# A change to a kernel

A Trainium2 kernel in Tile for eight cores. Each change is traced through the code before it is run; then its result is given, and at the end why.

## The inputs

From the reference program:

~~~python
kernel_name = 'mk_prb_d1_jaxref_r4_c28868'
~~~

The reference program's inputs, by name, type and shape, before any split over the cores:

~~~text
L0_attn_x: bfloat16 [4, 512, 512]
L0_attn_Wq: bfloat16 [512, 512]
L0_attn_bq: bfloat16 [512]
L0_attn_Wk: bfloat16 [512, 512]
L0_attn_bk: bfloat16 [512]
L0_attn_Wv: bfloat16 [512, 512]
L0_attn_bv: bfloat16 [512]
L0_attn_Wo: bfloat16 [512, 512]
L0_attn_bo: bfloat16 [512]
L0_ffn_gate_cp: bfloat16 [8134]
L0_ffn_up_cp: bfloat16 [8134]
L0_ffn_down_cp: bfloat16 [8134]
~~~

## The kernel

This version passes the check below.

~~~python
import numpy as np
import ml_dtypes
import concourse.bass as bass
from concourse import mybir
from concourse.libnrt import ArmIdentity, get_dma_mask_from_physical
BF = mybir.dt.bfloat16
F32 = mybir.dt.float32
I32 = mybir.dt.int32
AF = mybir.ActivationFunctionType
OP = mybir.AluOpType
ET = mybir.EngineType
AX = mybir.AxisListType
NCTRL = 8134
NB, BQ, NTAP = 52, 20, 6
KR = BQ * NTAP
XW = 1024
PADL = 16
SAFE = 60.0
QS = float(1.0 / np.sqrt(32.0))
GROUPS = [list(range(8))]
UNITS = {4: (0, 0, 4), 5: (0, 4, 8), 6: (1, 0, 4), 7: (1, 4, 6), 8: (1, 6, 8)}
NARM = 128
KOFF = [0, 512, 896, 1152]
def input_shard_spec():
    return {
        "L0_attn_x": (("core_b", "hbm"), None, None),
        "L0_attn_Wq": (None, "core_a"),
        "L0_attn_Wk": (None, "core_a"),
        "L0_attn_Wv": (None, "core_a"),
        "L0_attn_Wo": ("core_a", None),
        "L0_attn_bq": ("core_a",),
        "L0_attn_bk": ("core_a",),
        "L0_attn_bv": ("core_a",),
    }
def _xq(ql):
    return (ql // 140) * 139 + ql % 140
def _spline_tables():
    n = 2048 * 512
    t = np.linspace(0.0, NCTRL - 1.0, n, dtype=np.float64)
    i = np.clip(np.floor(t).astype(np.int64), 0, NCTRL - 2)
    f = (t - i).astype(np.float32).astype(np.float64)
    f2, f3 = f * f, f * f * f
    co = np.stack([0.5 * (-f + 2 * f2 - f3), 0.5 * (2 - 5 * f2 + 3 * f3),
                   0.5 * (f + 4 * f2 - 3 * f3), 0.5 * (-f2 + f3)])
    idx = np.stack([np.clip(i + k, 0, NCTRL - 1) for k in (-1, 0, 1, 2)])
    nt = np.zeros((8, BQ, NTAP, NB, 128), np.float64)
    base = []
    ql = np.arange(1024)
    x = _xq(ql)
    pp = np.arange(128)
    for c in range(8):
        s = (1024 * c + ql)[:, None] * 128 + pp[None, :]
        ix = idx[:, s] - x[None, :, None]
        lo = int(ix.min())
        assert ix.max() - lo < NTAP, (c, lo, ix.max())
        base.append(lo)
        for k in range(4):
            np.add.at(nt, (c, (ql % BQ)[:, None], ix[k] - lo, (ql // BQ)[:, None], pp[None, :]), co[k][s])
    assert min(base) + PADL >= 0
    assert max(base) + NTAP + XW <= NCTRL + PADL
    return nt.reshape(8, KR, NB * 128).astype(ml_dtypes.bfloat16), base
SLOPE = 2.0 ** (-0.5 * (np.arange(16) + 1))
def _attn_tables():
    out = np.zeros((8, 128, 40), np.float32)
    for c in range(8):
        half = c // 4
        for g in range(2):
            for qt in range(4):
                for h in range(4):
                    out[c, :, g * 16 + qt * 4 + h] = SLOPE[half * 8 + g * 4 + h] * (384 - 128 * qt)
        out[c, :, 32] = 1.0 / 16 if half else 1.0
        for h in range(4):
            out[c, 32 * h, 36 + h] = 1.0
    return out
def _bf(a):
    return np.asarray(a, np.float32).astype(ml_dtypes.bfloat16)
def _shift_tables():
    out = np.zeros((8, 128, 2, 512), ml_dtypes.bfloat16)
    q = np.arange(512)
    for c in range(8):
        for g in range(2):
            for h in range(4):
                sl = SLOPE[c // 4 * 8 + g * 4 + h]
                hi = _bf(sl)
                lo = _bf(sl - np.float32(hi))
                o = out[c, 32 * h:32 * h + 32, g]
                o[0] = _bf(-sl * (q - 511.0))
                for r in range(1, 16):
                    o[r] = _bf((q % 128) // 8 == r - 1)
                o[16] = o[18] = hi
                o[17] = o[19] = lo
    return out
def _aug_tables():
    out = np.zeros((32, 4, 2, 128), np.float32)
    k = np.arange(128)
    out[0] = 1.0
    for r in range(1, 16):
        out[r, :, 0, :] = np.where(k >= 8 * r, -30000.0, 0.0)
    for kt in range(4):
        out[16:18, kt] = 128.0 * kt - 512.0
        out[18:20, kt] = k + 1.0
    return np.tile(_bf(out), (4, 1, 1, 1))
def _const_tables():
    out = np.zeros((128, 128 + BQ * 2 + 128 + 32), np.float32)
    out[:, 0:128] = np.eye(128)
    for r in range(KR):
        out[r, 128 + r // NTAP] = 1.0
        out[r, 128 + BQ + r // NTAP] = 0.5
    out[:, 168:296] = 1.0
    a = np.arange(128)
    out[:, 296:328] = a[:, None] // 32 == np.arange(32)[None, :] % 4
    return _bf(out)
def kernel(tc, ins, outs):
    nc = tc.nc
    x_d = ins["L0_attn_x"]
    wq_d, wk_d, wv_d, wo_d = (ins["L0_attn_W" + s] for s in "qkvo")
    bq_d, bk_d, bv_d, bo_d = (ins["L0_attn_b" + s] for s in "qkvo")
    cps = [ins["L0_ffn_%s_cp" % s] for s in ("gate", "up", "down")]
    out_d = outs[0].rearrange("b s d -> (b s) d")
    nt_np, base = _spline_tables()
    NTD = nc.inline_tensor(nt_np, name="spline_nt")
    ATD = nc.inline_tensor(_attn_tables(), name="attn_tab")
    STD = nc.inline_tensor(_shift_tables(), name="shift_tab")
    GTD = nc.inline_tensor(_aug_tables(), name="aug_tab")
    CTD = nc.inline_tensor(_const_tables(), name="const_tab")
    for c in range(8):
        assert (c * 65066 + 883) // 64 == base[c] + PADL
    sb = tc.sbuf_pool(name="sb", bufs=1)
    psF = tc.psum_pool(name="psF", bufs=2)
    psC = tc.psum_pool(name="psC", bufs=2)
    dr = tc.tile_pool(name="dr", bufs=1, space=bass.MemoryType.DRAM)
    wk = tc.sbuf_pool(name="wkp", bufs=3)
    with sb as sb, psF as psF, psC as psC, dr as dr, wk as wkp, tc.manual_schedule():
        phase = {}
        def open_banks(bufs):
            if phase:
                phase["cm"].__exit__(None, None, None)
            phase["cm"] = tc.psum_pool(name="psA%d" % len(phase), bufs=bufs)
            phase["pool"] = phase["cm"].__enter__()
            phase[len(phase)] = None
        def bank1(name):
            return phase["pool"].tile([128, 512], F32, name=name, tag="A")
        def bank4(name):
            return phase["pool"].tile([128, 4, 512], F32, name=name, tag="A")
        def bankF(name):
            return psF.tile([128, 512], F32, name=name, tag="F")
        def bankC(name):
            return psC.tile([128, 512], F32, name=name, tag="C")
        cpad = dr.tile([2 * PADL + 3 * NCTRL], BF, name="cpad")
        def cpd(w):
            return dict(out=cpad[PADL + w * NCTRL:PADL + (w + 1) * NCTRL].rearrange("(a b) -> a b", a=14), in_=cps[w][:].rearrange("(a b) -> a b", a=14))
        warm = sb.tile([128, 512], BF, name="warm")
        nc.vector.memset(warm[:], 0.0)
        x_sb = sb.tile([128, 4, 512], BF, name="x_sb")
        xr = x_d[0].rearrange("(t p) f -> p t f", p=128)
        wsb = {}
        for nm_, d in (("q", wq_d), ("k", wk_d), ("v", wv_d)):
            wsb[nm_] = sb.tile([128, 4, 256], BF, name="w" + nm_)
        actw = sb.tile([128, 2], F32, name="actw")
        eps = sb.tile([128, 1], F32, name="eps")
        nc.vector.memset(eps[:], 1e-5)
        for t in range(4):
            (nc.scalar if t % 2 else nc.sync).dma_start(out=x_sb[:, t, :], in_=xr[:, t, :])
        nc.scalar.activation(actw[:, 0:1], warm[:, 0:1], AF.Sqrt)
        for w in range(3):
            nc.gpsimd.dma_start(**cpd(w))
        ends, pads = cpad[0:PADL], cps[0][0:PADL]
        nc.scalar.dma_start(out=bass.AP(tensor=ends.tensor, offset=ends.offset, ap=[[PADL + 3 * NCTRL, 2], [1, PADL]]),
                            in_=bass.AP(tensor=pads.tensor, offset=pads.offset, ap=[[0, 2], [1, PADL]]))
        ct = sb.tile([128, 328], BF, name="ct")
        nc.sync.dma_start(out=ct[:], in_=CTD[:])
        ident, rmask, rmaskh, ones = ct[:, 0:128], ct[0:KR, 128:148], ct[0:KR, 148:168], ct[:, 168:296]
        hsel = ct[:, 296:328]
        pid = nc.sync.partition_id()
        bqk = sb.tile([128, 4], BF, name="bqk")
        nc.scalar.dma_start(out=wsb["q"][:], in_=wq_d[:].rearrange("(c p) n -> p c n", p=128))
        cpx = sb.tile([KR, 3, XW], BF, name="cpx")
        off = nc.sync.snap((pid * 65066 + 883) // 64)
        nt = sb.tile([KR, NB, 128], BF, name="nt")
        def ntload(a, b):
            nc.sync.dma_start(out=nt[:, a:b, :].rearrange("p a b -> p (a b)"),
                              in_=NTD[bass.ds(pid, 1), :, a * 128:b * 128].rearrange("a p f -> (a p) f"))
        nc.sync.dma_start(out=wsb["k"][:], in_=wk_d[:].rearrange("(c p) n -> p c n", p=128))
        ntload(0, 16)
        nc.sync.dma_start(out=bqk[:, 0:2], in_=bq_d[:].rearrange("(g p) -> p g", p=128))
        nc.sync.dma_start(out=bqk[:, 2:4], in_=bk_d[:].rearrange("(g p) -> p g", p=128))
        srcw = cpad[bass.ds(off, 2 * NCTRL + XW)]
        for w in range(3):
            nc.sync.dma_start(out=cpx[:, w, :], in_=bass.AP(tensor=srcw.tensor, offset=srcw.offset + w * NCTRL, ap=[[0, BQ], [1, NTAP], [1, XW]]))
        ntload(16, 32)
        nc.sync.dma_start(out=wsb["v"][:], in_=wv_d[:].rearrange("(c p) n -> p c n", p=128))
        ntload(32, 52)
        at = sb.tile([128, 40], F32, name="at")
        nc.sync.dma_start(out=at[:], in_=ATD[bass.ds(pid, 1), :, :].rearrange("a p f -> (a p) f"))
        nm = sb.tile([128, 2, 512], BF, name="nm")
        nc.sync.dma_start(out=nm[:], in_=STD[bass.ds(pid, 1), :, :, :].rearrange("a p g f -> (a p) g f"))
        aug = sb.tile([128, 4, 2, 128], BF, name="aug")
        nc.sync.dma_start(out=aug[:], in_=GTD[:])
        bvb = sb.tile([128, 256], BF, name="bvb")
        nc.sync.dma_start(out=bvb[:], in_=bv_d[:].unsqueeze(0).to_broadcast([128, 256]))
        bob = sb.tile([128, 512], BF, name="bob")
        nc.sync.dma_start(out=bob[:], in_=bo_d[:].unsqueeze(0).to_broadcast([128, 512]))
        wo = sb.tile([128, 2, 512], BF, name="wo")
        nc.sync.dma_start(out=wo[:], in_=wo_d[:].rearrange("(g p) n -> p g n", p=128))
        pidv = nc.vector.partition_id()
        halfv = pidv // 4
        def warmup(n):
            wp = bankC("wp")
            for _ in range(n):
                nc.tensor.matmul(wp[:], lhsT=warm[:, 0:128], rhs=warm[:], start=True, stop=True)
        gu = [sb.tile([128, 2, 2, 4, 128], BF, name="gu%d" % i) for i in range(1, 4)]
        dw = sb.tile([128, 8, 512], BF, name="dw")
        rb = [sb.tile([128, 512], BF, name="rb%d" % i) for i in range(2)]
        ob = [[sb.tile([128, k, 256], BF, name="ob%d%d" % (i, k)) for k in (3, 4)] for i in range(4)]
        warmup(8)
        arms = {a.logical: a for a in (ArmIdentity(k, n=NARM) for k in range(NARM))}
        def mask(a, b):
            return get_dma_mask_from_physical(a.pa.phys, b.pa.phys)
        def bits(m):
            return bin(m).count("1")
        def send(arm, peer, dst, src, sem):
            cc.remote_dma(dst, src, remote_sem=sem, pid=peer.pa.pnc, routing_id=peer.pa.rid, dma_engine_mask=mask(arm, peer))
        bqf = sb.tile([128, 4], F32, name="bqf")
        st = sb.tile([128, 4, 6], F32, name="st")
        mv = sb.tile([128, 4, 2], F32, name="mv")
        ve = sb.tile([128, 4], F32, name="ve")
        rs = sb.tile([128, 4], F32, name="rs")
        xn = sb.tile([128, 4, 512], BF, name="xn")
        xnT = sb.tile([128, 4, 512], BF, name="xnT")
        def stats(t):
            nc.vector.bn_stats(st[:, t, :], x_sb[:, t, :])
        def aggr(t):
            nc.vector.bn_aggr(mv[:, t, :], st[:, t, :])
        def rstd(t):
            nc.scalar.activation(ve[:, t:t + 1], mv[:, t, 1:2], AF.Sqrt, bias=eps[:])
        def recs(t):
            nc.vector.reciprocal(rs[:, t:t + 1], ve[:, t:t + 1])
        def norm(t):
            nc.vector.tensor_scalar(xn[:, t, :], x_sb[:, t, :], mv[:, t, 0:1], rs[:, t:t + 1], op0=OP.subtract, op1=OP.mult)
        stats(0)
        aggr(0)
        rstd(0)
        stats(1)
        recs(0)
        norm(0)
        aggr(1)
        rstd(1)
        stats(2)
        recs(1)
        norm(1)
        aggr(2)
        rstd(2)
        stats(3)
        recs(2)
        norm(2)
        aggr(3)
        rstd(3)
        nc.vector.tensor_scalar(bqf[:, 0:2], bqk[:, 0:2], QS, None, op0=OP.mult)
        nc.vector.tensor_copy(bqf[:, 2:4], bqk[:, 2:4])
        recs(3)
        norm(3)
        def xpose(t):
            tp = psF.tile([128, 4, 128], BF, name="tp", tag="F")
            for c in range(4):
                nc.tensor.transpose(tp[:, c, :], xn[:, t, c * 128:(c + 1) * 128], ident)
            nc.scalar.copy(xnT[:, :, t * 128:(t + 1) * 128], tp[:])
        cc_cm = tc.collective(replica_groups=GROUPS, shared_outs=[t[:] for t in gu + [dw] + rb] + [o[:] for p in ob for o in p], sems=14)
        cc = cc_cm.__enter__()
        wt = sb.tile([128, 512], F32, name="wt")
        nc.gpsimd.iota(wt[:], pattern=[[1, 512]], base=-511, channel_multiplier=0, allow_small_or_imprecise_dtypes=True)
        nc.gpsimd.affine_select(wt[:, 384:512], wt[:, 384:512], pattern=[[-1, 128]], compare_op=OP.is_ge, fill=-3e7, base=0, channel_multiplier=1)
        qT = sb.tile([128, 2, 512], BF, name="qT")
        kT = sb.tile([128, 2, 512], BF, name="kT")
        v = sb.tile([128, 4, 256], BF, name="v")
        R = sb.tile([KR, NB, 3, BQ], BF, name="R")
        wgu = sb.tile([128, 2, 2, 4, 128], BF, name="wgu")
        wd8 = sb.tile([128, 2, 4, 512], BF, name="wd8")
        M = sb.tile([128, 2, 4, 4], F32, name="M")
        Mt = sb.tile([128, 4, 4, 32], BF, name="Mt")
        P = [sb.tile([128, 4, 1280], BF, name="P%d" % g) for g in range(2)]
        ctx = sb.tile([128, 2, 2, 2, 128], BF, name="ctx")
        pq = []
        def qq(t):
            if t == 0:
                pq.extend(bankC("pq") for _ in range(2))
            for g in range(2):
                for c in range(4):
                    nc.tensor.matmul(pq[g][:, t * 128:(t + 1) * 128], lhsT=wsb["q"][:, c, g * 128:(g + 1) * 128], rhs=xnT[:, c, t * 128:(t + 1) * 128],
                                     start=c == 0, stop=c == 3)
            if t == 3:
                for g in range(2):
                    nc.scalar.activation(qT[:, g, :], pq[g][:], AF.Identity, bias=bqf[:, g:g + 1], scale=QS)
        def kk(g):
            pk = bankF("pk")
            for c in range(4):
                nc.tensor.matmul(pk[:], lhsT=wsb["k"][:, c, g * 128:(g + 1) * 128], rhs=xnT[:, c, :], start=c == 0, stop=c == 3)
            nc.scalar.activation(kT[:, g, :], pk[:], AF.Identity, bias=bqf[:, 2 + g:3 + g])
        pvs = {}
        def vv(t):
            t2, tt = t // 2, t % 2
            if tt == 0:
                pvs[t2] = psC.tile([128, 2, 256], F32, name="pv", tag="C")
            for c in range(4):
                nc.tensor.matmul(pvs[t2][:, tt, :], lhsT=xnT[:, c, t * 128:(t + 1) * 128], rhs=wsb["v"][:, c, :], start=c == 0, stop=c == 3)
        def vev(t2):
            nc.vector.tensor_tensor(v[:, t2 * 2:t2 * 2 + 2, :], pvs[t2][:], bvb[:].unsqueeze(1).to_broadcast([128, 2, 256]), op=OP.add)
        def masks(w):
            m = rmaskh if w == 2 else rmask
            i0 = cpx[:, w, 0:973]
            i0 = bass.AP(tensor=i0.tensor, offset=i0.offset, ap=[list(i0.ap[0]), [139, 7], [20, 7], [1, 20]])
            nc.vector.tensor_tensor(R[:, 0:49, w, :].rearrange("p (g b) q -> p g b q", g=7), i0,
                                    m.unsqueeze(1).unsqueeze(1).to_broadcast([KR, 7, 7, BQ]), op=OP.mult)
            nc.vector.tensor_tensor(R[:, 49:51, w, :], cpx[:, w, 973:1013].rearrange("p (b q) -> p b q", b=2),
                                    m.unsqueeze(1).to_broadcast([KR, 2, BQ]), op=OP.mult)
            nc.vector.tensor_tensor(R[:, 51, w, 0:4], cpx[:, w, 1013:1017], m[:, 0:4], op=OP.mult)
        spl = {}
        def spline(bk):
            ps = spl[bk] = (bankF if bk == 4 else bank1)("ps")[:, 0:480].rearrange("p (w q) -> p w q", w=3)
            nq = 160 if bk < 6 else 64
            for b8 in range(8):
                b = bk * 8 + b8
                if b >= NB:
                    break
                m = min(BQ, nq - b8 * BQ)
                nc.tensor.matmul(ps[:, :, b8 * BQ:b8 * BQ + m], lhsT=nt[:, b, :], rhs=R[:, b, :, 0:m], start=True, stop=True)
        def splineg(bk, act):
            nq = 160 if bk < 6 else 64
            o0, no = bk * 40, nq // 4
            lo = o0
            while lo < o0 + no:
                hi = min(o0 + no, (lo // 128 + 1) * 128)
                dst, src = wgu[:, lo // 128, :, :, lo % 128:lo % 128 + hi - lo], spl[bk][:, 0:2, (lo - o0) * 4:(hi - o0) * 4].rearrange("p w (o c) -> p w c o", c=4)
                (nc.scalar.copy if act else nc.vector.tensor_copy)(dst, src)
                lo = hi
        def splined(bk):
            nq = 160 if bk < 6 else 64
            dst = wd8[:, :, 0, :].rearrange("p h (i o) -> p h i o", i=8)[:, :, :, bk * 10:bk * 10 + nq // 16]
            src = spl[bk][:, 2, 0:nq].rearrange("p (o h i) -> p h i o", h=2, i=8)
            nc.scalar.copy(dst, src)
        def smax(g, qt):
            kw = (qt + 1) * 128
            s2 = bank4("s2")
            for h in range(4):
                r = slice(32 * h, 32 * h + 32)
                nc.tensor.matmul(s2[:, h, 0:kw], lhsT=qT[r, g, qt * 128:qt * 128 + 128], rhs=kT[r, g, 0:kw], start=True, stop=True)
            for h in range(4):
                full = wkp.tile([128, 512], F32, name="full")
                nc.vector.scalar_tensor_tensor(full[:, 0:kw], wt[:, 512 - kw:512], float(SLOPE[g * 4 + h]), s2[:, h, 0:kw], op0=OP.mult, op1=OP.add)
                nc.vector.reduce_max(M[:, g, qt, h:h + 1], full[:, 0:kw], axis=AX.X)
        def nmx(g):
            nc.vector.memset(Mt[:], 0.0)
            nc.vector.tensor_tensor(Mt[:, :, :, 0], at[:, g * 16:g * 16 + 16].rearrange("p (a b) -> p a b", a=4), M[:, g], op=OP.subtract)
            tp = phase["pool"].tile([128, 4, 1024], BF, name="tpm", tag="A")[:, :, 0:128]
            for qt in range(4):
                nc.tensor.transpose(tp[:, qt, :], Mt[:, qt].rearrange("p a b -> p (a b)"), ident)
            for h in range(4):
                r = slice(32 * h, 32 * h + 1)
                nc.vector.tensor_copy(nm[r, g, :].rearrange("p (a b) -> p a b", a=4), tp[r])
        def sexp(g, kt):
            n = 512 - kt * 128
            s1 = bank4("s1")
            for h in range(4):
                r = slice(32 * h, 32 * h + 32)
                nc.tensor.matmul(s1[:, h, 0:n], lhsT=kT[r, g, kt * 128:kt * 128 + 128], rhs=qT[r, g, kt * 128:512], start=True, stop=False)
            for h in range(4):
                r = slice(32 * h, 32 * h + 32)
                nc.tensor.matmul(s1[:, h, 0:128], lhsT=aug[r, kt, 0, :], rhs=nm[r, g, kt * 128:kt * 128 + 128], start=False, stop=kt == 3)
            if kt < 3:
                for h in range(4):
                    r = slice(32 * h, 32 * h + 32)
                    nc.tensor.matmul(s1[:, h, 128:n], lhsT=aug[r, kt, 1, :], rhs=nm[r, g, kt * 128 + 128:512], start=False, stop=True)
            nc.scalar.activation(P[g][:, :, KOFF[kt]:KOFF[kt] + n], s1[:, :, 0:n], AF.Exp)
            dg = P[g][:, :, KOFF[kt]:KOFF[kt] + 128]
            nc.gpsimd.affine_select(dg, dg, pattern=[[0, 4], [1, 128]], compare_op=OP.is_ge, fill=0.0, base=0, channel_multiplier=-1)
        pcl = {}
        def av(g, kt):
            n = 512 - kt * 128
            if kt == 0:
                pcl[g] = (bankC("pc"), bankC("pl"))
            pc, pl = pcl[g]
            for h in range(4):
                r = slice(32 * h, 32 * h + 32)
                nc.tensor.matmul(pc[r, kt * 128:512], lhsT=v[:, kt, (g * 4 + h) * 32:(g * 4 + h) * 32 + 32], rhs=P[g][:, h, KOFF[kt]:KOFF[kt] + n],
                                 start=kt == 0, stop=kt == 3)
            for h in range(4):
                r = slice(32 * h, 32 * h + 32)
                nc.tensor.matmul(pl[r, kt * 128:512], lhsT=ones[:, 0:32], rhs=P[g][:, h, KOFF[kt]:KOFF[kt] + n], start=kt == 0, stop=kt == 3)
        rds = {}
        def recip(g):
            dt_ = sb.tile([128, 16, 32], F32, name="dt%d" % g)
            nc.vector.transpose(dt_[:].rearrange("p a b -> p (a b)"), pcl[g][1][:])
            rds[g] = dt_
        def recip2(g):
            dt_ = rds[g]
            rf = sb.tile([128, 16], F32, name="rf%d" % g)
            rds[g] = sb.tile([128, 512], F32, name="rd%d" % g)
            nc.vector.reciprocal(rf[:], dt_[:, :, 0])
            nc.vector.tensor_copy(dt_[:], rf[:].unsqueeze(2).to_broadcast([128, 16, 32]))
            nc.vector.transpose(rds[g][:], dt_[:].rearrange("p a b -> p (a b)"))
        def ctxo(g, half):
            po = halfv if half else 1 - halfv
            c = slice(half * 256, half * 256 + 256)
            nc.vector.tensor_tensor(ctx[:, g, :, bass.ds(po, 1), :].rearrange("p s a t -> p s (a t)"), pcl[g][0][:, c].rearrange("p (s t) -> p s t", s=2),
                                    rds[g][:, c].rearrange("p (s t) -> p s t", s=2), op=OP.mult)
        sq = sb.tile([128, 2, 2, 512], BF, name="sq")
        def square(eng, w, g):
            eng.tensor_tensor(sq[:, w, g, :], (qT, kT)[w][:, g, :], (qT, kT)[w][:, g, :], op=OP.mult)
        def norms():
            pn = bankF("pn")
            for i in range(4):
                w, g = i // 2, i % 2
                nc.tensor.matmul(pn[32 * i:32 * i + 32, :], lhsT=hsel, rhs=sq[:, w, g, :], start=True, stop=True)
            return pn
        def nmax(pn):
            mx = sb.tile([128, 1], BF, name="mx")
            nc.vector.reduce_max(mx[:], pn[:], axis=AX.X)
            return mx
        fq = {}
        def flag(pn, mx):
            nc.tensor.matmul(pn[0:1, 0:128], lhsT=mx[:], rhs=ident, start=True, stop=True)
            fq["row"] = sb.tile([1, 128], F32, name="row")
            nc.vector.tensor_copy(fq["row"][:], pn[0:1, 0:128])
        def flag2():
            bnd = sb.tile([1, 1], F32, name="bnd")
            jk = sb.tile([1, 64], F32, name="jk")
            row = fq["row"]
            nc.vector.tensor_tensor_reduce(out=jk[:], in0=row[:, 0:64], in1=row[:, 64:128], scale=1.0, scalar=0.0, op0=OP.mult, op1=OP.max, accum_out=bnd[:])
            fl = sb.tile([1, 1], I32, name="fl")
            nc.vector.tensor_scalar(fl[:], bnd[:], SAFE * SAFE, None, op0=OP.is_gt)
            return fl
        def true_max(fl):
            unsafe = nc.values_load(fl[0:1, 0:1], engines=(ET.PE, ET.DVE))
            with tc.If(unsafe == 1, preferred_fallthrough_block=False):
                for g in range(2):
                    for qt in range(4):
                        smax(g, qt)
                    nmx(g)
        def sendgu():
            for arm in tc.SwitchCoreId([ET.Pool], n=NARM):
                for i in range(1, 4):
                    peer = arms[arm.logical ^ i]
                    send(arm, peer, gu[i - 1][:], wgu[:], cc.sems[i - 1])
                for i in range(1, 4):
                    cc.wait_inc(cc.sems[i - 1], bits(mask(arms[arm.logical ^ i], arm)), acquire=[gu[i - 1][:]])
        v8 = wd8[:].rearrange("p h d (u v f) -> p h d u v f", u=2, v=2)
        def spread(d):
            if d == 1:
                for e in range(2):
                    nc.gpsimd.tensor_copy(v8[:, :, 1, :, e], v8[:, :, 0, :, 1 - e])
            else:
                for e in range(2):
                    nc.gpsimd.tensor_copy(v8[:, :, d, e], v8[:, :, d - 2, 1 - e])
        def senddw():
            inc = cc.remote_dma_broadcast_einops(dw[:], wd8[:].rearrange("p a b f -> p (a b) f"), remote_sem=cc.sems[3], rearrange="R p S f -> S p R f")
            cc.wait_inc(cc.sems[3], inc, acquire=[dw[:]])
        it_sb = sb.tile([128, 2, 8, 2, 128], BF, name="it_sb")
        xo = sb.tile([128, 4, 2, 2, 128], BF, name="xo")
        xb = sb.tile([128, 2, 512], F32, name="xb")
        its = {}
        def ffn(i, w):
            if i < 4:
                ks, rhs, dst = range(2 * i, 2 * i + 2), xo[:, :, 0].rearrange("p c a b -> p c (a b)"), it_sb[:, 0, 2 * i:2 * i + 2].rearrange("p k a b -> p k (a b)")
            else:
                po, a, b = UNITS[i]
                ks, rhs, dst = range(a, b), xo[:, :, 1, po], it_sb[:, 1, a:b, po]
            n = 256 if i < 4 else 128
            pt = psC.tile([128, len(ks), n], F32, name="pgu", tag="C") if i >= 7 and w == 1 else psF.tile([128, len(ks), n], F32, name="pgu", tag="F")
            for j, k in enumerate(ks):
                for c in range(4):
                    nc.tensor.matmul(pt[:, j, :], lhsT=(gu[k // 2 - 1] if k > 1 else wgu)[:, k % 2, w, c, :],
                                     rhs=rhs[:, c], start=c == 0, stop=c == 3)
            if w == 0:
                th = wkp.tile([128, len(ks), n], F32, name="th")
                nc.scalar.activation(th[:], pt[:], AF.Tanh, scale=0.5)
                sg = wkp.tile([128, len(ks), n], BF, name="sg")
                nc.vector.scalar_tensor_tensor(sg[:], th[:], 1.0, pt[:], op0=OP.add, op1=OP.mult)
                its[i] = sg
            else:
                nc.vector.tensor_tensor(dst, its[i][:], pt[:], op=OP.mult)
        part = sb.tile([128, 2, 512], BF, name="part")
        mine = [sb.tile([128, 512], BF, name="mine%d" % i) for i in range(2)]
        accs = {}
        def oproj(st_, po, lo=0, hi=512, start=False, stop=False):
            if start:
                accs[st_, po, lo] = bank1("acc")[:, 0:hi - lo]
            for g in range(2):
                nc.tensor.matmul(accs[st_, po, lo], lhsT=ctx[:, g, st_, po, :], rhs=wo[:, g, lo:hi], start=start and g == 0, stop=stop and g == 1)
        def down(st_, po, lo=0, hi=512, ks=range(8), start=False, stop=False):
            if start:
                accs[st_, po, lo] = bank1("acc")[:, 0:hi - lo]
            for k in ks:
                nc.tensor.matmul(accs[st_, po, lo], lhsT=it_sb[:, st_, k, po, :], rhs=dw[:, lo // 64:hi // 64, k * 64:(k + 1) * 64],
                                 start=start and k == ks[0], stop=stop and k == ks[-1])
        def pcopy(st_):
            nc.scalar.copy(part[:, st_, :], accs[st_, 0, 0])
        def addpart(st_):
            nc.vector.tensor_tensor(xb[:, st_, :], xb[:, st_, :], rb[st_][:], op=OP.add)
        def final(st_, lo, hi):
            nc.vector.tensor_tensor(mine[st_][:, lo:hi], accs[st_, 1, lo], xb[:, st_, lo:hi], op=OP.add)
        def exchange(parts, halves=()):
            for arm in tc.SwitchCoreId([ET.Pool], n=NARM):
                r = arm.logical % 8
                root, peer = arms[arm.logical - r], arms[arm.logical ^ 4]
                for n, s_, lo, hi in parts if r else ():
                    far = r // 4
                    send(arm, root, ob[n][far][:, r - (4 if far else 1), :], mine[s_][:, lo:hi], cc.sems[6 + 2 * n + far])
                for s_ in halves:
                    send(arm, peer, rb[s_][:], part[:, s_, :], cc.sems[4 + s_])
                for s_ in halves:
                    cc.wait_inc(cc.sems[4 + s_], bits(mask(peer, arm)), acquire=[rb[s_][:]])
                if r == 0:
                    for n, s_, lo, hi in parts:
                        for far, ks in ((0, range(1, 4)), (1, range(4, 8))):
                            cc.wait_inc(cc.sems[6 + 2 * n + far], sum(bits(mask(arms[arm.logical + k], root)) for k in ks), acquire=[ob[n][far][:]])
        def store(parts):
            with tc.If(pid == 0):
                for n, st_, lo, hi in parts:
                    dst = out_d.rearrange("(r t p) f -> p r t f", r=8, t=2)[:, :, st_, lo:hi]
                    nc.sync.dma_start(out=dst[:, 0], in_=mine[st_][:, lo:hi])
                for n, st_, lo, hi in parts:
                    dst = out_d.rearrange("(r t p) f -> p r t f", r=8, t=2)[:, :, st_, lo:hi]
                    nc.sync.dma_start(out=dst[:, 2:8:2], in_=ob[n][0][:])
                    nc.sync.dma_start(out=dst[:, 1:8:2], in_=ob[n][1][:])
        def xos(half):
            po = halfv if half else 1 - halfv
            nc.vector.tensor_copy(xo[:, :, :, bass.ds(po, 1), :].rearrange("p c s a t -> p c s (a t)"), xnT[:, :, half * 256:half * 256 + 256].rearrange("p c (s t) -> p c s t", s=2))
        def xbias():
            nc.vector.tensor_tensor(xb[:], x_sb[:, bass.ds(halfv * 2, 2), :], bob[:].unsqueeze(1).to_broadcast([128, 2, 512]), op=OP.add)
        open_banks(4)
        xpose(0)
        xpose(1)
        qq(0)
        xos(0)
        qq(1)
        xpose(2)
        xpose(3)
        qq(2)
        qq(3)
        for w in range(3):
            masks(w)
        kk(0)
        square(nc.gpsimd, 0, 1)
        nc.gpsimd.tensor_scalar(wt[:], wt[:], at[:, 32:33], None, op0=OP.mult)
        kk(1)
        square(nc.vector, 0, 0)
        xos(1)
        square(nc.vector, 1, 0)
        for bk in range(4):
            spline(bk)
        square(nc.vector, 1, 1)
        pn = norms()
        splineg(0, True)
        splined(0)
        splineg(1, False)
        splineg(2, True)
        splined(1)
        vv(0)
        mx = nmax(pn)
        nc.scalar.activation(actw[:, 1:2], warm[:, 0:1], AF.Exp)
        vv(1)
        flag(pn, mx)
        splineg(3, False)
        fl = flag2()
        vv(2)
        vv(3)
        for bk in (4, 5, 6):
            spline(bk)
        splineg(4, True)
        splined(2)
        splineg(5, True)
        splineg(6, True)
        sendgu()
        for bk in range(3, 7):
            splined(bk)
        open_banks(1)
        true_max(fl)
        vev(0)
        vev(1)
        spread(1)
        spread(2)
        sexp(0, 0)
        spread(3)
        ffn(0, 0)
        ffn(0, 1)
        sexp(0, 1)
        av(0, 0)
        ffn(1, 0)
        sexp(0, 2)
        av(0, 1)
        ffn(1, 1)
        sexp(0, 3)
        senddw()
        av(0, 2)
        ffn(4, 0)
        sexp(1, 0)
        av(0, 3)
        recip(0)
        ffn(4, 1)
        recip2(0)
        ffn(6, 0)
        ctxo(0, 0)
        ctxo(0, 1)
        sexp(1, 1)
        ffn(6, 1)
        ffn(2, 0)
        sexp(1, 2)
        av(1, 0)
        ffn(2, 1)
        sexp(1, 3)
        av(1, 1)
        ffn(3, 0)
        av(1, 2)
        av(1, 3)
        recip(1)
        ffn(3, 1)
        ffn(5, 0)
        ffn(5, 1)
        recip2(1)
        ctxo(1, 0)
        ctxo(1, 1)
        xbias()
        open_banks(4)
        down(0, 0, start=True)
        down(1, 0, start=True)
        oproj(0, 0, stop=True)
        pcopy(0)
        oproj(1, 0, stop=True)
        pcopy(1)
        exchange([], (0, 1))
        addpart(0)
        for lo, hi in ((0, 256), (256, 512)):
            oproj(0, 1, lo, hi, start=True)
            down(0, 1, lo, hi, stop=True)
            final(0, lo, hi)
        early = [(0, 0, 0, 256), (1, 0, 256, 512)]
        exchange(early)
        store(early)
        addpart(1)
        ffn(7, 0)
        ffn(7, 1)
        ffn(8, 0)
        ffn(8, 1)
        oproj(1, 1, 0, 256, start=True)
        down(1, 1, 0, 256, range(8), stop=True)
        oproj(1, 1, 256, 512, start=True)
        down(1, 1, 256, 512, range(8), stop=True)
        final(1, 0, 256)
        final(1, 256, 512)
        last = [(2, 1, 0, 256), (3, 1, 256, 512)]
        exchange(last)
        store(last)
        phase["cm"].__exit__(None, None, None)
        cc_cm.__exit__(None, None, None)
~~~

## The check

Each version is built for the chip and then run in the instruction-level simulator with its race detector on. The run must end, and the outputs must be finite and agree with the reference within bounds. A version can fail by a data race, a semaphore race, a deadlock, NaN or inf, wrong values, a read of memory that it has not written, or a refusal by the build. The simulator fills memory that was never written with NaN and refuses most reads of bytes that still belong to an earlier tile. Tile gives a tile its slot at its first write; tiles of one tag take their slots in the order in which the code first writes them, while other ready work may be reordered; a deadlock over slots is found when the kernel is built.

## Change 1, to the kernel above

~~~diff
--- before.py
+++ after.py
@@ -173,31 +173,31 @@
         hsel = ct[:, 296:328]
         pid = nc.sync.partition_id()
         bqk = sb.tile([128, 4], BF, name="bqk")
-        nc.scalar.dma_start(out=wsb["q"][:], in_=wq_d[:].rearrange("(c p) n -> p c n", p=128))
+        nc.gpsimd.dma_start(out=wsb["q"][:], in_=wq_d[:].rearrange("(c p) n -> p c n", p=128))
         cpx = sb.tile([KR, 3, XW], BF, name="cpx")
         off = nc.sync.snap((pid * 65066 + 883) // 64)
         nt = sb.tile([KR, NB, 128], BF, name="nt")
         def ntload(a, b):
             nc.sync.dma_start(out=nt[:, a:b, :].rearrange("p a b -> p (a b)"),
                               in_=NTD[bass.ds(pid, 1), :, a * 128:b * 128].rearrange("a p f -> (a p) f"))
+        bvb = sb.tile([128, 256], BF, name="bvb")
         nc.sync.dma_start(out=wsb["k"][:], in_=wk_d[:].rearrange("(c p) n -> p c n", p=128))
-        ntload(0, 16)
         nc.sync.dma_start(out=bqk[:, 0:2], in_=bq_d[:].rearrange("(g p) -> p g", p=128))
         nc.sync.dma_start(out=bqk[:, 2:4], in_=bk_d[:].rearrange("(g p) -> p g", p=128))
         srcw = cpad[bass.ds(off, 2 * NCTRL + XW)]
         for w in range(3):
             nc.sync.dma_start(out=cpx[:, w, :], in_=bass.AP(tensor=srcw.tensor, offset=srcw.offset + w * NCTRL, ap=[[0, BQ], [1, NTAP], [1, XW]]))
-        ntload(16, 32)
         nc.sync.dma_start(out=wsb["v"][:], in_=wv_d[:].rearrange("(c p) n -> p c n", p=128))
-        ntload(32, 52)
+        ntload(0, 24)
+        nc.sync.dma_start(out=bvb[:], in_=bv_d[:].unsqueeze(0).to_broadcast([128, 256]))
+        ntload(24, 40)
+        ntload(40, 52)
         at = sb.tile([128, 40], F32, name="at")
         nc.sync.dma_start(out=at[:], in_=ATD[bass.ds(pid, 1), :, :].rearrange("a p f -> (a p) f"))
         nm = sb.tile([128, 2, 512], BF, name="nm")
         nc.sync.dma_start(out=nm[:], in_=STD[bass.ds(pid, 1), :, :, :].rearrange("a p g f -> (a p) g f"))
         aug = sb.tile([128, 4, 2, 128], BF, name="aug")
         nc.sync.dma_start(out=aug[:], in_=GTD[:])
-        bvb = sb.tile([128, 256], BF, name="bvb")
-        nc.sync.dma_start(out=bvb[:], in_=bv_d[:].unsqueeze(0).to_broadcast([128, 256]))
         bob = sb.tile([128, 512], BF, name="bob")
         nc.sync.dma_start(out=bob[:], in_=bo_d[:].unsqueeze(0).to_broadcast([128, 512]))
         wo = sb.tile([128, 2, 512], BF, name="wo")
@@ -237,28 +237,6 @@
             nc.vector.reciprocal(rs[:, t:t + 1], ve[:, t:t + 1])
         def norm(t):
             nc.vector.tensor_scalar(xn[:, t, :], x_sb[:, t, :], mv[:, t, 0:1], rs[:, t:t + 1], op0=OP.subtract, op1=OP.mult)
-        stats(0)
-        aggr(0)
-        rstd(0)
-        stats(1)
-        recs(0)
-        norm(0)
-        aggr(1)
-        rstd(1)
-        stats(2)
-        recs(1)
-        norm(1)
-        aggr(2)
-        rstd(2)
-        stats(3)
-        recs(2)
-        norm(2)
-        aggr(3)
-        rstd(3)
-        nc.vector.tensor_scalar(bqf[:, 0:2], bqk[:, 0:2], QS, None, op0=OP.mult)
-        nc.vector.tensor_copy(bqf[:, 2:4], bqk[:, 2:4])
-        recs(3)
-        norm(3)
         def xpose(t):
             tp = psF.tile([128, 4, 128], BF, name="tp", tag="F")
             for c in range(4):
@@ -290,20 +268,26 @@
             if t == 3:
                 for g in range(2):
                     nc.scalar.activation(qT[:, g, :], pq[g][:], AF.Identity, bias=bqf[:, g:g + 1], scale=QS)
-        def kk(g):
-            pk = bankF("pk")
-            for c in range(4):
-                nc.tensor.matmul(pk[:], lhsT=wsb["k"][:, c, g * 128:(g + 1) * 128], rhs=xnT[:, c, :], start=c == 0, stop=c == 3)
-            nc.scalar.activation(kT[:, g, :], pk[:], AF.Identity, bias=bqf[:, 2 + g:3 + g])
+        pk = []
+        def kk(t):
+            if t == 0:
+                pk.extend(bank1("pk") for _ in range(2))
+            for g in range(2):
+                for c in range(4):
+                    nc.tensor.matmul(pk[g][:, t * 128:(t + 1) * 128], lhsT=wsb["k"][:, c, g * 128:(g + 1) * 128], rhs=xnT[:, c, t * 128:(t + 1) * 128],
+                                     start=c == 0, stop=c == 3)
+            if t == 3:
+                nc.scalar.activation(kT[:, 0, :], pk[0][:], AF.Identity, bias=bqf[:, 2:3])
+                nc.vector.tensor_scalar(kT[:, 1, :], pk[1][:], bqf[:, 3:4], None, op0=OP.add)
         pvs = {}
         def vv(t):
             t2, tt = t // 2, t % 2
             if tt == 0:
-                pvs[t2] = psC.tile([128, 2, 256], F32, name="pv", tag="C")
+                pvs[t2] = bank1("pv")[:].rearrange("p (a b) -> p a b", a=2)
             for c in range(4):
                 nc.tensor.matmul(pvs[t2][:, tt, :], lhsT=xnT[:, c, t * 128:(t + 1) * 128], rhs=wsb["v"][:, c, :], start=c == 0, stop=c == 3)
         def vev(t2):
-            nc.vector.tensor_tensor(v[:, t2 * 2:t2 * 2 + 2, :], pvs[t2][:], bvb[:].unsqueeze(1).to_broadcast([128, 2, 256]), op=OP.add)
+            nc.vector.tensor_tensor(v[:, t2 * 2:t2 * 2 + 2, :], pvs[t2], bvb[:].unsqueeze(1).to_broadcast([128, 2, 256]), op=OP.add)
         def masks(w):
             m = rmaskh if w == 2 else rmask
             i0 = cpx[:, w, 0:973]
@@ -315,7 +299,7 @@
             nc.vector.tensor_tensor(R[:, 51, w, 0:4], cpx[:, w, 1013:1017], m[:, 0:4], op=OP.mult)
         spl = {}
         def spline(bk):
-            ps = spl[bk] = (bankF if bk == 4 else bank1)("ps")[:, 0:480].rearrange("p (w q) -> p w q", w=3)
+            ps = spl[bk] = bank1("ps")[:, 0:480].rearrange("p (w q) -> p w q", w=3)
             nq = 160 if bk < 6 else 64
             for b8 in range(8):
                 b = bk * 8 + b8
@@ -332,11 +316,11 @@
                 dst, src = wgu[:, lo // 128, :, :, lo % 128:lo % 128 + hi - lo], spl[bk][:, 0:2, (lo - o0) * 4:(hi - o0) * 4].rearrange("p w (o c) -> p w c o", c=4)
                 (nc.scalar.copy if act else nc.vector.tensor_copy)(dst, src)
                 lo = hi
-        def splined(bk):
+        def splined(bk, act):
             nq = 160 if bk < 6 else 64
             dst = wd8[:, :, 0, :].rearrange("p h (i o) -> p h i o", i=8)[:, :, :, bk * 10:bk * 10 + nq // 16]
             src = spl[bk][:, 2, 0:nq].rearrange("p (o h i) -> p h i o", h=2, i=8)
-            nc.scalar.copy(dst, src)
+            (nc.scalar.copy if act else nc.vector.tensor_copy)(dst, src)
         def smax(g, qt):
             kw = (qt + 1) * 128
             s2 = bank4("s2")
@@ -406,7 +390,7 @@
         def square(eng, w, g):
             eng.tensor_tensor(sq[:, w, g, :], (qT, kT)[w][:, g, :], (qT, kT)[w][:, g, :], op=OP.mult)
         def norms():
-            pn = bankF("pn")
+            pn = bankC("pn")
             for i in range(4):
                 w, g = i // 2, i % 2
                 nc.tensor.matmul(pn[32 * i:32 * i + 32, :], lhsT=hsel, rhs=sq[:, w, g, :], start=True, stop=True)
@@ -457,18 +441,27 @@
         xo = sb.tile([128, 4, 2, 2, 128], BF, name="xo")
         xb = sb.tile([128, 2, 512], F32, name="xb")
         its = {}
-        def ffn(i, w):
+        def ffn(i, w, post=True):
             if i < 4:
-                ks, rhs, dst = range(2 * i, 2 * i + 2), xo[:, :, 0].rearrange("p c a b -> p c (a b)"), it_sb[:, 0, 2 * i:2 * i + 2].rearrange("p k a b -> p k (a b)")
+                ks, rhs = range(2 * i, 2 * i + 2), xo[:, :, 0].rearrange("p c a b -> p c (a b)")
             else:
                 po, a, b = UNITS[i]
-                ks, rhs, dst = range(a, b), xo[:, :, 1, po], it_sb[:, 1, a:b, po]
+                ks, rhs = range(a, b), xo[:, :, 1, po]
             n = 256 if i < 4 else 128
             pt = psC.tile([128, len(ks), n], F32, name="pgu", tag="C") if i >= 7 and w == 1 else psF.tile([128, len(ks), n], F32, name="pgu", tag="F")
             for j, k in enumerate(ks):
                 for c in range(4):
                     nc.tensor.matmul(pt[:, j, :], lhsT=(gu[k // 2 - 1] if k > 1 else wgu)[:, k % 2, w, c, :],
                                      rhs=rhs[:, c], start=c == 0, stop=c == 3)
+            if post:
+                ffnpost(i, w, pt)
+            return pt
+        def ffnpost(i, w, pt):
+            if i < 4:
+                ks, dst, n = range(2 * i, 2 * i + 2), it_sb[:, 0, 2 * i:2 * i + 2].rearrange("p k a b -> p k (a b)"), 256
+            else:
+                po, a, b = UNITS[i]
+                ks, dst, n = range(a, b), it_sb[:, 1, a:b, po], 128
             if w == 0:
                 th = wkp.tile([128, len(ks), n], F32, name="th")
                 nc.scalar.activation(th[:], pt[:], AF.Tanh, scale=0.5)
@@ -527,61 +520,88 @@
         def xbias():
             nc.vector.tensor_tensor(xb[:], x_sb[:, bass.ds(halfv * 2, 2), :], bob[:].unsqueeze(1).to_broadcast([128, 2, 512]), op=OP.add)
         open_banks(4)
+        stats(0)
+        aggr(0)
+        rstd(0)
+        stats(1)
+        aggr(1)
+        rstd(1)
+        recs(0)
+        norm(0)
         xpose(0)
+        stats(2)
+        aggr(2)
+        recs(1)
+        norm(1)
+        rstd(2)
         xpose(1)
+        stats(3)
+        aggr(3)
+        recs(2)
+        norm(2)
+        rstd(3)
         qq(0)
+        qq(1)
+        recs(3)
+        norm(3)
+        xpose(2)
+        nc.vector.tensor_scalar(bqf[:, 0:2], bqk[:, 0:2], QS, None, op0=OP.mult)
+        nc.vector.tensor_copy(bqf[:, 2:4], bqk[:, 2:4])
+        kk(0)
+        xpose(3)
+        kk(1)
         xos(0)
-        qq(1)
-        xpose(2)
-        xpose(3)
+        for w in range(3):
+            masks(w)
         qq(2)
         qq(3)
-        for w in range(3):
-            masks(w)
-        kk(0)
         square(nc.gpsimd, 0, 1)
         nc.gpsimd.tensor_scalar(wt[:], wt[:], at[:, 32:33], None, op0=OP.mult)
-        kk(1)
+        xos(1)
         square(nc.vector, 0, 0)
-        xos(1)
+        kk(2)
+        kk(3)
         square(nc.vector, 1, 0)
-        for bk in range(4):
+        square(nc.vector, 1, 1)
+        nc.scalar.activation(actw[:, 1:2], warm[:, 0:1], AF.Exp)
+        for t in range(4):
+            vv(t)
+        vev(0)
+        pn = norms()
+        mx = nmax(pn)
+        vev(1)
+        for bk in range(3):
             spline(bk)
-        square(nc.vector, 1, 1)
-        pn = norms()
+        flag(pn, mx)
+        fl = flag2()
         splineg(0, True)
-        splined(0)
+        splined(0, True)
         splineg(1, False)
+        splined(1, False)
         splineg(2, True)
-        splined(1)
-        vv(0)
-        mx = nmax(pn)
-        nc.scalar.activation(actw[:, 1:2], warm[:, 0:1], AF.Exp)
-        vv(1)
-        flag(pn, mx)
+        splined(2, True)
+        for bk in (3, 4):
+            spline(bk)
         splineg(3, False)
-        fl = flag2()
-        vv(2)
-        vv(3)
-        for bk in (4, 5, 6):
+        splined(3, False)
+        splineg(4, True)
+        for bk in (5, 6):
             spline(bk)
-        splineg(4, True)
-        splined(2)
-        splineg(5, True)
+        splineg(5, False)
         splineg(6, True)
         sendgu()
-        for bk in range(3, 7):
-            splined(bk)
+        splined(4, True)
+        splined(6, True)
+        p0 = [ffn(0, w, post=False) for w in range(2)]
         open_banks(1)
         true_max(fl)
-        vev(0)
-        vev(1)
+        splined(5, False)
         spread(1)
         spread(2)
+        for w in range(2):
+            ffnpost(0, w, p0[w])
         sexp(0, 0)
         spread(3)
-        ffn(0, 0)
-        ffn(0, 1)
         sexp(0, 1)
         av(0, 0)
         ffn(1, 0)
@@ -613,19 +633,17 @@
         av(1, 3)
         recip(1)
         ffn(3, 1)
+        recip2(1)
         ffn(5, 0)
-        ffn(5, 1)
-        recip2(1)
         ctxo(1, 0)
         ctxo(1, 1)
+        ffn(5, 1)
         xbias()
         open_banks(4)
-        down(0, 0, start=True)
-        down(1, 0, start=True)
-        oproj(0, 0, stop=True)
-        pcopy(0)
-        oproj(1, 0, stop=True)
-        pcopy(1)
+        for st_ in range(2):
+            down(st_, 0, start=True)
+            oproj(st_, 0, stop=True)
+            pcopy(st_)
         exchange([], (0, 1))
         addpart(0)
         for lo, hi in ((0, 256), (256, 512)):
~~~

### Trace

1. The hunks in diff order.
 - The wq load moves to the gpsimd queue. `bvb` is declared and loaded earlier, and the `ntload` pieces become 0–24, 24–40 and 40–52.
 - The stats/aggr/rstd/recs/norm block and the `bqf` writes move below the collective's opening, after `open_banks(4)`.
 - `kk` runs per query tile into two `bank1("pk")` tiles (tag A). Group 1 is evacuated by VectorE.
 - `vv` puts `pv` in tag A. `spline(4)` moves from tag F to A. `splined` gains `act`. `norms` moves `pn` from F to C.
 - `ffn` is split into matmuls and `ffnpost`.
 - The body is reordered. `vev` comes early, `p0` is filled before `open_banks(1)`, and `splined(5, False)` comes after `open_banks(1)` and `true_max(fl)`.
 - `recip2(1)` moves up, and the two partial `down`/`oproj` chains become a loop.

2. Loads. `ntload(0, 24)`, `(24, 40)` and `(40, 52)` cover blocks 0..51 without gap or overlap. `spline(0)` reads b 0–7 and `spline(6)` reads b 48–51, all within written parts. `bvb` is written before `vev(0)` reads it. The wq load is a plain copy, legal on gpsimd. `bqf` is written after both `bqk` loads and before the `kk(3)` and `qq(3)` evacuations are issued.

3. Norm chain. Can the new order block an engine on a later instruction? ScalarE issues rstd(0), rstd(1), copy of xpose(0), rstd(2), copy of xpose(1), rstd(3). VectorE issues recs(0), norm(0), stats(2), aggr(2), recs(1), norm(1), stats(3), aggr(3), recs(2). `recs(2)` needs rstd(2), which follows only the xpose(0) copy, which needs norm(0). `recs(3)` needs rstd(3), behind the xpose(1) copy, which needs norm(1). Every wait points backward.

4. `kk`. The t-th call fills columns t*128 to t*128+128 of both pk banks, each chain being c=0 start to c=3 stop. The Trainium skill says a first matmul clears the bank's has_written bits, not its data. Each earlier column chain has finished by then, so the later start leaves its sums intact. `kT[:, 1, :]` comes from a VectorE add with a [128,1] fp32 pointer, one PSUM input and an SBUF output, which is legal.

5. Tag C holds wp, pq, pq, pn, then pc and pl, and at the end the pgu tiles of `ffn(7, 1)` and `ffn(8, 1)`. The second pq needs wp's slot, whose only accessors are the warm-up matmuls. pn takes a slot after the pq evacuations at `qq(3)`, issued earlier. No cycle is visible there. Tag F holds the tp tiles, then p0's two. `sexp` takes no F tile, and `ffn(1, 0)` asks for F after `ffnpost(0, ...)`, so that also closes.

6. Tag A in the first phase, four slots of one bank each. First writes: pk0, pk1, pv0, pv1, then ps0..ps6.
 - ps0 takes pk0's slot, freed by the ScalarE activation in `kk(3)`. ps1 takes pk1's, freed by the VectorE add.
 - ps2 takes pv0's slot after `vev(0)`. ps3 takes pv1's after `vev(1)`. Both come before `spline` in the code.
 - ps4 needs one of the earlier ps tiles done, ps5 a second and ps6 a third: `splineg(0, True)` and `splined(0, True)`, `splineg(1, False)` and `splined(1, False)`, and the same pair for 2 all precede `spline(4)`.
 The first phase closes with ps3..ps6 as last tenants.

7. Who reads ps3..ps6, and when? ps3: `splineg(3, False)`, `splined(3, False)`. ps4: `splineg(4, True)`, `splined(4, True)`. ps6: `splineg(6, True)`, `splined(6, True)`. These come before `open_banks(1)`. ps5: `splineg(5, False)` before, but `splined(5, False)` after both `open_banks(1)` and `true_max(fl)`. Before the change, `for bk in range(3, 7): splined(bk)` stood above `open_banks(1)`, so no tag-A tile of the first pool was touched after its exit. Its late `vev` calls read psC tiles, which stay open.

8. Does the second pool take ps5's bank? psF takes 2 banks and psC 2, so 4 of 8 are left. The first pool uses 4×1 and the second 1×4 (`[128, 4, 512]` F32 is 8 KiB per partition). The second pool's only slot is exactly the first pool's four banks, so it includes ps5's.

9. What writes that slot first? `true_max` traces `smax(0, 0)` inside `tc.If(unsafe == 1, ...)`. `s2 = bank4("s2")` is first written there by PE matmuls, ahead of `splined(5, False)` in code order. `preferred_fallthrough_block=False` does not remove the block from the build, so s2 must get its slot whether or not the data enter the branch.

10. Is the wait satisfiable? A tile's release depends on all its accessors, and ps5's last accessor is the VectorE copy in `splined(5, False)`. s2's first write therefore waits for that copy. The copy sits on VectorE's in-order queue after the whole If, because `tc.manual_schedule()` is in force and an If block is one unit that outside instructions cannot enter. Inside the If, VectorE runs `scalar_tensor_tensor(... s2[:, h, 0:kw] ...)`, which waits on the PE write of s2. The cycle is: s2 write → release of ps5 → `splined(5)` on DVE → end of If on DVE → read of s2 → s2 write.

11. Could reordering lift the copy above the If? The If uses engines PE and DVE, and manual scheduling keeps the written order. Nothing printed moves it. If the pool exit instead released ps5 outright, the later read would be of a closed pool's tile, with s2 as owner of the bytes. That would be a refusal or a stale read, not a pass. The printed lines do not show the exit's own handling.

12. Remaining places. `ffnpost` for 0 uses `its[0]` set at w=0, before w=1. `splined(5)` would precede `spread(1)`, so wd8 order is right. `recip2(1)` follows `recip(1)`. `ffn(5, 1)` writes it_sb before `down(1, 0)` reads po=0. The loop over `st_` keeps four acc slots in order. No second fault appears.

13. Forecast: the only fault found is ps5's read placed after its pool closed and behind a branch that claims the same four banks. The cycle over the slot exists at build time on every input, so it is met first, as a deadlock. A refusal or a read of foreign bytes is the lesser alternative.

Verdict before the run: it deadlocks (chance of passing: 14 in 100).

### Result

The version deadlocked.

~~~text
concourse.bass_interp.DeadlockException: Deadlock detected!
Core 0, ins I-1250, BassTilePoolBoundary (release boundary of pool psA0) from kernel.py::137 deadlocked waiting for instruction I-1417, InstTensorCopy from kernel.py::323 to complete in instruction I-1250
Core 0, ins I-1251, BassTilePoolBoundary (alloc boundary of pool psA3) from kernel.py::139 deadlocked waiting for instruction I-1250, BassTilePoolBoundary (release boundary of pool psA0) from kernel.py::137 to complete in instruction I-1251
Core 0, ins I-1258, BassTileConditionalBlock from kernel.py::417 deadlocked waiting for instruction I-1251, BassTilePoolBoundary (alloc boundary of pool psA3) from kernel.py::139 to complete in instruction I-1258
Core 0, ins I-1417, InstTensorCopy from kernel.py::323 deadlocked waiting for instruction I-1258, BassTileConditionalBlock from kernel.py::417 to start in instruction I-1417
Core 0, ins I-1418, InstTensorCopy from kernel.py::433 deadlocked waiting for instruction I-1417, InstTensorCopy from kernel.py::323 to complete in instruction I-1418
Core 0, ins I-1419, InstTensorCopy from kernel.py::433 deadlocked waiting for instruction I-1417, InstTensorCopy from kernel.py::323 to complete in instruction I-1419
Core 0, ins I-1419, InstTensorCopy from kernel.py::433 deadlocked waiting for instruction I-1418, InstTensorCopy from kernel.py::433 to start in instruction I-1419
Core 0, ins I-1420, InstTensorCopy from kernel.py::436 deadlocked waiting for instruction I-1417, InstTensorCopy from kernel.py::323 to complete in instruction I-1420
Core 0, ins I-1420, InstTensorCopy from kernel.py::436 deadlocked waiting for instruction I-1419, InstTensorCopy from concourse/kernels
~~~

## Trying a fix

Step 10 found it: I-1417 is the copy in `splined(5, False)`; release boundary I-1250 of psA0 waits for it, alloc boundary I-1251 of psA3 for I-1250, conditional I-1258 for I-1251, and I-1417 for I-1258. The last line is cut. The copy must precede `open_banks(1)`.

~~~diff
--- before.py
+++ after.py
@@ -592,9 +592,9 @@
         sendgu()
         splined(4, True)
+        splined(5, False)
         splined(6, True)
         p0 = [ffn(0, w, post=False) for w in range(2)]
         open_banks(1)
         true_max(fl)
-        splined(5, False)
         spread(1)
         spread(2)
~~~

With the copy ahead of `open_banks(1)`, every reader of ps3 to ps6 is issued before the pool closes, and VectorE reaches it after `splineg(5, False)`, waiting only for backward work. No tile or byte is added. The two p0 tiles stay in psF across the branch, which takes no F tile, and `ffnpost` frees them before `ffn(1, 0)`. The remaining risk is a second fault hidden by this deadlock in the reordered phases; the walk over tags A, C and F shows none. Chance of passing: 88 in 100.

The patched version passed the check.

The run confirms that moving `splined(5, False)` above `open_banks(1)` cures the deadlock, and that no second fault was hidden behind it in this check; the patched version was not run on a chip. The patch gives up only the copy's place behind the branch. Another place would be directly after `splineg(5, False)`. The change's other hunks passed together; none was tested alone.

## Why change 1 failed

The deciding rule comes from the message: a pool's release boundary waits for the last accessor of its tiles, and the allocation of the next pool in the same banks waits for that boundary. It is the boundary between the pools that closes the cycle, before any tile of the second pool is written.

Before the change `for bk in range(3, 7):` with `splined(bk)` stood above `open_banks(1)`, so no reader of a first-pool tile was left behind the branch.

On a chip. The build stops while the instructions are being ordered, so no program exists and nothing reaches a chip.

The trace in hindsight. Steps 7 to 9 hold and decide the case: the ps5 read behind both `open_banks(1)` and the branch, the shared four banks, and a branch that claims them.

Step 10 has the right cycle of code lines but a false chain, "s2 write → release of ps5 → `splined(5)` on DVE → end of If on DVE". The message names no s2 write: it has the pool boundaries and the block held as a whole, and the copy waits for the block to start, not to end.

Step 11 leaves open a pool exit that "released ps5 outright", and says that the exit's handling is not printed. The message settles that the exit waits. The slot and bank counts of steps 6 and 8 stand when recounted. Step 12's finding of no second fault agrees with the pass of the patched version.

To carry over. When a change moves a read of a pool's tile below the call that closes that pool, look at what stands between the two on the read's engine. Where the written order is kept, work there that needs tiles of the next pool in the same banks, as the conditional block does here, closes a cycle.
